# A change to a kernel

A Trainium2 kernel in raw Bass. Each change is traced through the code before it is run; then its result is given, and at the end why.

## The kernel

This version passes the check below. Parts that the changes do not touch are left out, as marked.

~~~python
from contextlib import ExitStack
import numpy as np
import concourse.bass as bass
from concourse import mybir
F32 = mybir.dt.float32
BF16 = mybir.dt.bfloat16
U32 = mybir.dt.uint32
ALU = mybir.AluOpType
ACT = mybir.ActivationFunctionType
AX = mybir.AxisListType.X
P = 128
B, T, D = 4, 256, 256
TT = B * T // P
KD = D // P
CH = 512
NCH = B * T // CH
# ... lines 17 to 31 left out
B_SIZES = {"down": KD * P, "up": D, "router": KD * E1, "sh1": P, "sh2": P, "core": KD * D,
           "w1": sum(HID), "w2": sum(FB1) * P}
L_SIZES = {"q2": 512, "qp2": 512, "k2": 512, "kp2": 512, "v2": 512, "o2": 512,
           "q3": 512, "qp3": 512, "k3": 512, "kp3": 512, "v3": 512, "o3": 512,
           "up3": 2048, "gate3": 2048, "dn3": 2048,
           "router2": KD * (E2 + 1)}
V_SIZES = {"b_up0": 8, "ln1_g": 2, "ln1_b": 2, "ln2_g": 2, "ln2_b": 2, "u": 2,
# ... lines 39 to 45 stand in the diff
        at[name] = (n, size)
        n += size
    return at, n
A_AT, A_N = columns(A_SIZES)
B_AT, B_N = columns(B_SIZES)
L_AT, L_N = columns(L_SIZES)
# ... lines 52 to 59 left out
C_AT, C_N = columns(C_SIZES)
def shape_constants():
    c = np.zeros((P, C_N), np.float32)
    def put(name, a):
        at, n = C_AT[name]
# ... lines 65 to 69 left out
    for hd, paired in ((32, False), (8, True), (16, False)):
# ... lines 71 to 74 left out
        first = d % 2 == 0 if paired else d < hd // 2
# ... lines 76 to 78 left out
        rows = np.zeros((P, r, 4))
# ... lines 80 to 83 left out
        cols = np.zeros((P, r, 32))
# ... lines 85 to 94 left out
def build_decoder(nc, x, ctx, wa, wb, wl, w2f, vec, rowv, const, out):
    es = ExitStack()
    def sb(name, shape, dt=F32):
        return es.enter_context(nc.sbuf_tensor(name, shape, dt))
    def sem(name):
        return es.enter_context(nc.semaphore(name))
    X = sb("X", [P, TT, D])
    H = sb("H", [P, TT, D])
    HT = sb("HT", [P, KD, B * T])
# ... lines 104 to 117 stand in the diff
        return v if k is None else v.rearrange("p (k n) -> p k n", k=k)
    wA = lambda name, k=None: part(WA, A_AT, name, k)
    wB = lambda name, k=None: part(WB, B_AT, name, k)
    wL = lambda name, k=None: part(WA, L_AT, name, k)
    vv = lambda name: part(VEC, V_AT, name)
# ... lines 123 to 126 left out
        return a.rearrange("b (h p) d -> p (b h) d", p=P)
    names = ["x_in0", "x_in1", "ctx_in", "const_in", "a_in", "b_in", "late_in", "ctx_turned", "ctx_copied", "masks_made",
             "stats", "moments", "std", "rstd", "normed", "turned", "turned_out",
             "q_staged", "k_staged", "v_staged", "scores", "row_max", "bias", "exps", "turn_a", "turn_b",
             "copied_a", "copied_b", "pv", "den_inv", "heads_out", "head_tmp", "masked",
# ... lines 132 to 137 stand in the diff
    def link(eng, ins, name):
        done[name] += 1
        ins.then_inc(S[name], 1)
        eng.wait_ge(S[name], done[name])
    def load_all():
        with nc.Block() as block:
            @block.sync
            def _(sp):
                half = TT // 2
                sp.dma_start(X[:, 0:half, :], tok(x)[:, 0:half, :]).then_inc(S["x_in0"], 16)
                sp.dma_start(X[:, half:TT, :], tok(x)[:, half:TT, :]).then_inc(S["x_in1"], 16)
                sp.dma_start(CST[:], const).then_inc(S["const_in"], 16)
                raw = sum(A_SIZES[n] for n in RAW_A)
                last = A_AT["wr"][0]
                sp.dma_start(WA[:, 0:raw], wa[:, 0:raw]).then_inc(S["a_in"], 16)
                sp.dma_start(CX[:], tok(ctx)).then_inc(S["ctx_in"], 16)
                sp.dma_start(VEC[:], vec).then_inc(S["b_in"], 16)
                sp.dma_start(ROW[:], rowv.to_broadcast([P, R_N])).then_inc(S["b_in"], 16)
                sp.dma_start(WA[:, last:A_N], wa[:, raw:]).then_inc(S["b_in"], 16)
                sp.dma_start(WB[:], wb).then_inc(S["b_in"], 16)
    def turn_context():
        with nc.Block() as block:
            @block.vector
            def _(dve):
                dve.tensor_copy(identb[:], ident)
                dve.tensor_scalar(maskb[:], cst("tril"), -1.0, -NEG, ALU.add, ALU.mult)
            @block.tensor
            def _(pe):
                pe.wait_ge(S["ctx_in"], 16)
                for g in range(TT // 2):
                    for k in range(KD):
                        for j in range(2):
                            last = pe.transpose(PS[:, g, k * 256 + j * P:k * 256 + (j + 1) * P],
                                                CX[:, 2 * g + j, k * P:(k + 1) * P], ident)
                    last.then_inc(S["ctx_turned"], 1)
            @block.scalar
            def _(act):
                for g in range(TT // 2):
# ... lines 176 to 182 stand in the diff
            mom = st.enter_context(nc.sbuf_tensor("mom" + tag, [P, TT, 2], F32))
            std = st.enter_context(nc.sbuf_tensor("std" + tag, [P, TT], F32))
            rstd = st.enter_context(nc.sbuf_tensor("rstd" + tag, [P, TT], F32))
            NG = TT // 2
            d = dict(done)
            tbank = (lambda g: 2 * g) if rows is not None else (lambda g: g)
            with nc.Block() as block:
                @block.vector
                def _(dve):
                    def measure(g):
                        if first:
                            dve.wait_ge(S[f"x_in{g // 2}"], 16)
                        if rows is not None:
                            dve.wait_ge(S["o_proj"], d["o_proj"] + 2 * g + 2)
                        if pre is not None:
                            pre(dve, g)
                        for t in (2 * g, 2 * g + 1):
                            dve.bn_stats(stats[:, t, :], src[:, t, :]).then_inc(S["stats"], 1)
# ... lines 201 to 203 left out
                    def apply(g):
# ... lines 205 to 207 left out
                        for t in (2 * g, 2 * g + 1):
                            dve.tensor_scalar(dst[:, t, :], src[:, t, :], mom[:, t, 0:1], rstd[:, t:t + 1],
                                              ALU.subtract, ALU.mult).then_inc(S["normed"], 1)
# ... lines 211 to 216 left out
                def _(act):
# ... lines 218 to 223 left out
                    def copy(g):
                        act.wait_ge(S["turned"], d["turned"] + g + 1)
                        src_ps = PS[:, tbank(g), :].rearrange("p (k n) -> p k n", k=KD)
                        if gain is None:
                            act.activation(dstT(slice(0, KD), g), src_ps, ACT.Copy)
                        else:
# ... lines 230 to 240 stand in the diff
                        def product(g):
                            lhs, rhs, nk = rows
                            for t in (2 * g, 2 * g + 1):
                                for k in range(nk):
                                    last = pe.matmul(PS[:, t, 0:D], lhs(k, t), rhs(k), start=k == 0, stop=k == nk - 1)
                                last.then_inc(S["o_proj"], 1)
                        def turn(g):
                            if first and g == 0:
                                pe.wait_ge(S["const_in"], 16)
                            pe.wait_ge(S["normed"], d["normed"] + 2 * g + 2)
                            for k in range(KD):
                                for j in range(2):
                                    last = pe.transpose(PS[:, tbank(g), k * 256 + j * P:k * 256 + (j + 1) * P],
                                                        dst[:, 2 * g + j, k * P:(k + 1) * P], ident)
                            last.then_inc(S["turned"], 1)
                        for g in range(NG + 2):
                            if rows is not None and g < NG:
                                product(g)
# ... lines 259 to 265 stand in the diff
            v = dst[:, 2 * g:2 * g + 2, :]
            link(dve, dve.tensor_tensor(v, v, PS[:, 2 * g:2 * g + 2, 0:D], ALU.add), "dve_chain")
        return pre
    def add_sums(scale=None):
        def pre(dve, g):
            v = X[:, 2 * g:2 * g + 2, :]
            ps = PS[:, 4 + g, :].rearrange("p (t n) -> p t n", t=2)
            link(dve, dve.tensor_tensor(v, ps, v, ALU.add), "dve_chain")
# ... lines 274 to 280 stand in the diff
        d = dict(done)
        tag = str(nc.next_id())
# ... lines 283 to 297 stand in the diff
                quad = p // 2
                slots = (2 * (p % 2), 2 * (p % 2) + 1)
                return quad, slots, (u * r + quad) % 2
            def steps():
                return [(u, p) for u in range(units) for p in range(npair)]
# ... lines 303 to 305 left out
                    return bb, i + 2
                return None if last else (bb + 1, i + 2 - NU)
            def batches(eng, body):
                body(0, False, True)
                with eng.Fori(1, B - 1) as bb:
# ... lines 311 to 321 stand in the diff
                                n = u * r + q
                                Q = bb * (units * r) + n
                                pool.wait_ge(S["scores"], Q * 2 + (2 * npair - 2 + d["scores"]))
                                pool.tensor_tensor(
                                    KM[:, n % 2], k_of(bb, u).rearrange("p (a t) -> p a t", a=1).to_broadcast([P, 4, T]),
# ... lines 327 to 339 stand in the diff
                def _(pe):
                    pe.nop().then_inc(S["scores"], 2 * npair)
                    pe.nop().then_inc(S["pv"], 2 * npair)
                    pe.nop().then_inc(S["turn_b"], 2)
                    def score(bb, i):
# ... lines 345 to 361 stand in the diff
                                                     start=False, stop=True, skip_group_check=True)
                        last.then_inc(S["scores"], 1)
                    def turn(bb, i):
                        G = bb * NU + i
                        ready = "masked" if softcap is not None else "exps"
                        pe.wait_ge(S[ready], G + ((1 if softcap is not None else 3) + d[ready]))
# ... lines 368 to 375 left out
                    def product(bb, i):
                        u, p = i // npair, i % npair
                        quad, slots, _ = where(u, p)
# ... lines 379 to 381 left out
                        if p == 0:
                            pe.wait_ge(S["v_staged"], bb * (2 * units) + (2 * u + 2 + d["v_staged"]))
                            pe.wait_ge(S["heads_out"], bb * units + (u + 1 + d["heads_out"]))
                        bank = PS[:, 6 + u % 2, :]
                        for n in range(2):
                            for what in range(2):
                                for h in range(2):
                                    s = slots[h]
                                    at = 32 * (s if what == 0 else (s + 2) % 4)
                                    lo = P if causal and n else 0
                                    src = PT[:, i % 2, h, T:width] if n else PT[:, i % 2, h, 0:T]
# ... lines 393 to 396 left out
                        last.then_inc(S["pv"], 1)
# ... lines 398 to 413 left out
                def _(dve):
                    dve.nop().then_inc(S["copied_a"], 1)
                    dve.nop().then_inc(S["heads_out"], 2)
                    def maxima(bb, i):
# ... lines 418 to 425 left out
                        dve.wait_ge(S["scores"], G + (1 + 2 * npair + d["scores"]))
# ... lines 427 to 435 left out
                        dve.tensor_scalar(NB[:, pr], MX[:, pr], -scale, None, ALU.mult).then_inc(S["bias"], 1)
                    def copy(bb, i):
                        G = bb * NU + i
                        dve.wait_ge(S["turn_a"], G + (1 + d["turn_a"]))
                        dve.wait_ge(S["pv"], G + (2 * npair - 1 + d["pv"]))
                        dve.tensor_copy(PT[:, i % 2, 0, 0:width], PS[:, 4, 0:width]).then_inc(S["copied_a"], 1)
                    def normalise(bb, u):
                        U = bb * units + u
                        bank = PS[:, 6 + u % 2, :]
                        dve.wait_ge(S["pv"], (U + 3) * npair + d["pv"])
                        dve.reciprocal(DI[:, u % 2, :], bank[:, T:2 * T]).then_inc(S["den_inv"], 1)
                        dve.wait_ge(S["den_inv"], U + (1 + d["den_inv"]))
                        dst, add = out_of(bb, u)
                        to = dst if add is None else OU[:, u % 2, :]
# ... lines 450 to 454 left out
                        if add is not None:
                            dve.wait_ge(S["heads_out"], U + (3 + d["heads_out"]))
# ... lines 457 to 474 left out
                def _(act):
                    act.nop().then_inc(S["copied_b"], 1)
                    act.nop().then_inc(S["exps"], 2)
                    def exps(bb, i):
# ... lines 479 to 481 left out
                        if softcap is not None:
                            act.wait_ge(S["scores"], G + (1 + 2 * npair + d["scores"]))
# ... lines 484 to 503 left out
                    def copy(bb, i):
                        G = bb * NU + i
                        act.wait_ge(S["turn_b"], G + (3 + d["turn_b"]))
                        act.wait_ge(S["pv"], G + (2 * npair - 1 + d["pv"]))
                        act.activation(PT[:, i % 2, 1, 0:width], PS[:, 5, 0:width], ACT.Copy).then_inc(S["copied_b"], 1)
                    exps(0, 0)
                    exps(0, 1)
                    def batch(bb, last, first=False):
                        for i in range(NU):
                            copy(bb, i)
                            nxt = ahead(bb, i, last)
                            if nxt is not None:
# ... lines 516 to 538 stand in the diff
                    if arrived is not None:
                        pe.wait_ge(*arrived)
                    for n, (a, ap, _, j, c) in enumerate(work):
                        if n >= 2:
                            pe.wait_ge(S["rope_sin"], d["rope_sin"] + n - 1)
                        for half, wt in enumerate((a, ap)):
# ... lines 545 to 548 left out
                    for t in range(TT):
                        if t >= 2:
                            pe.wait_ge(S["v_out"], d["v_out"] + t - 1)
                        for k in range(KD):
                            last = pe.matmul(PS[:, 4 + t % 2, 0:D], HT[:, k, t * P:(t + 1) * P], w["v"][:, k, :],
                                             start=k == 0, stop=k == KD - 1)
# ... lines 555 to 571 stand in the diff
        done["proj"] += len(work)
        done["rope_cos"] += len(work)
# ... lines 574 to 579 stand in the diff
            QT = st.enter_context(nc.sbuf_tensor(f"QT{layer}", [P, nq, B * T], F32))
            KT = st.enter_context(nc.sbuf_tensor(f"KT{layer}", [P, 2, B * T], F32))
            V = st.enter_context(nc.sbuf_tensor(f"V{layer}", [P, TT, D], F32))
            project(w, nq, hd, QT, KT, V, arrived)
            per = nq // 2
            attention(hd, nq, True, scale,
                      q_of=lambda b, u: QT[:, u, bass.ds(b * T, T)],
                      k_of=lambda b, u: KT[:, u // per, bass.ds(b * T, T)],
                      v_of=lambda b, u, n: V[:, 2 * b + n, (u // per) * P:(u // per + 1) * P],
                      out_of=lambda b, u: (QT[:, u, bass.ds(b * T, T)], None), softcap=softcap)
        return st, add_product(X), (lambda k, t: QT[:, k, t * P:(t + 1) * P], lambda k: w["o"][:, k, :], nq)
    def cross_attention(hd, gamma=None):
        attention(hd, 2, False, float(hd) ** -0.5,
                  q_of=lambda b, u: H[:, 2 * b + u, :],
                  k_of=lambda b, u: CX[:, 2 * b + u, :],
                  v_of=lambda b, u, n: CXT[:, n, bass.ds((2 * b + u) * P, P)],
                  out_of=lambda b, u: (X[:, 2 * b + u, :], True), gamma=gamma)
    def quantise_fp4():
# ... lines 598 to 600 left out
        with ExitStack() as st:
            def tmp(name, shape, dt=F32):
                return st.enter_context(nc.sbuf_tensor(name + tag, shape, dt))
# ... lines 604 to 608 left out
            with nc.Block() as block:
                @block.scalar
                def _(act):
# ... lines 612 to 616 left out
                    for g in range(8):
                        act.wait_ge(S["turned"], d["turned"] + g + 1)
                        if g < 4:
                            k, f = g // 2, 4 * (g % 2)
                            dst = wA("up0", KD)[:, k, f * P:(f + 4) * P]
# ... lines 622 to 648 left out
                def _(pe):
                    upT, dnT = wA("upT0", 8), wA("dnT0", KD)
                    for g in range(8):
                        pe.wait_ge(S["dve_mark"], d["dve_mark"] + 1 + g // 4)
                        for j in range(4):
                            if g < 4:
                                src = upT[:, 4 * (g % 2) + j, (g // 2) * P:(g // 2 + 1) * P]
                            else:
                                f = 2 * (g - 4) + j // 2
                                src = dnT[:, j % 2, f * P:(f + 1) * P]
                            last = pe.transpose(PS[:, g, j * P:(j + 1) * P], src, ident)
                        last.then_inc(S["turned"], 1)
# ... lines 661 to 663 left out
    def mlp(n, up, gate, down, mode, bias=None, scales=None, load=None, gates=None):
# ... lines 665 to 667 left out
        with ExitStack() as st:
            def tmp(name, shape, dt=F32):
                return st.enter_context(nc.sbuf_tensor(name + tag, shape, dt))
            AO = tmp("AO", [P, NCH, CH])
            MO = tmp("MO", [P, NCH, CH])
            HO = tmp("HO", [P, NCH, CH])
            with nc.Block() as block:
                if load is not None:
                    @block.sync
                    def _(sp):
                        load(sp, d)
                @block.tensor
                def _(pe):
                    def go_up(i, c):
                        if load is not None and c == 0:
                            pe.wait_ge(S[f"w_slot{i % RING2}"], 16 * (i // RING2 + 1))
                        if i >= 1:
                            name = "mult_out" if two else "act_out"
                            pe.wait_ge(S[name], d[name] + NCH * (i - 1) + c + 1)
# ... lines 687 to 691 left out
                    def go_down(i, c):
                        src, name = (HO, "pool_mark") if gates is not None else (MO, "mult_out") if two else (AO, "act_out")
# ... lines 694 to 738 left out
                    def _(pool):
                        row = rv("b_dn0").rearrange("p (a n) -> p a n", a=1).to_broadcast([P, TT, D])
                        pool.tensor_tensor(X[:], X[:], row, ALU.add).then_inc(S["pool_mark"], 1)
# ... lines 742 to 757 left out
    def mixing():
        tag = str(nc.next_id())
        st = ExitStack()
        def tmp(name, shape, dt=F32):
            return st.enter_context(nc.sbuf_tensor(name + tag, shape, dt))
# ... lines 763 to 766 left out
        RR = tmp("RR", [P, KD, B * T])
# ... lines 768 to 781 left out
        def products(pe, d, n, w, bank, wait=None):
# ... lines 783 to 792 left out
            def _(dve):
                dve.memset(AP_[:, :, :, 0:1], 0.0)
                dve.tensor_scalar(us[:], vv("u"), -float(np.log(1e-8)), None, ALU.add)
# ... lines 796 to 799 left out
            def _(dve):
                link(dve, dve.tensor_tensor(DF[:], cur, prev, ALU.subtract), "dve_chain")
                for n, mu in enumerate(("mu_r", "mu_k", "mu_v")):
                    mix(dve, d, n, mu)
                for m, (j, c) in enumerate(halves):
                    dve.wait_ge(S["act_out"], d["act_out"] + NHV + m + 1)
                    link(dve, dve.tensor_tensor(piece(RR, j, c), piece(RR, j, c), piece(EK, j, c), ALU.mult), "dve_chain")
                for m, (j, c) in enumerate(halves):
                    dve.wait_ge(S["up_ps"], d["up_ps"] + 2 * NHV + m + 1)
                    dve.tensor_tensor(piece(RR, j, c), piece(RR, j, c), PS[:, m, :], ALU.mult)
            @block.tensor
            def _(pe):
                products(pe, d, 0, wA("wr", KD), 0)
                products(pe, d, 1, wA("wk", KD), 4)
                products(pe, d, 2, wA("wv", KD), 0, "act_out")
            @block.scalar
            def _(act):
                for n in range(2):
                    for m, (j, c) in enumerate(halves):
                        act.wait_ge(S["up_ps"], d["up_ps"] + n * NHV + m + 1)
                        act.activation(piece((RR, EK)[n], j, c), PS[:, 4 * n + m, :], ACT.Sigmoid,
                                       **({"bias": us[:, j:j + 1]} if n else {})).then_inc(S["act_out"], 1)
# ... lines 822 to 829 left out
            def _(dve):
                link(dve, dve.tensor_tensor(DF[:], cur, prev, ALU.subtract), "dve_chain")
                for n, mu in enumerate(("cmu_k", "cmu_r")):
                    mix(dve, d, n, mu)
                for m, (j, c) in enumerate(halves):
                    dve.wait_ge(S["act_out"], d["act_out"] + m + 1)
                    dve.tensor_tensor(piece(EK, j, c), piece(EK, j, c), PS[:, m, :], ALU.mult)
            @block.tensor
            def _(pe):
                products(pe, d, 0, wA("ck", KD), 0)
                pe.wait_ge(S["dve_mark"], d["dve_mark"] + 2 * KD)
                for t in range(TT):
                    for k in range(KD):
                        last = pe.matmul(PS[:, 4 + t // 2, (t % 2) * D:(t % 2 + 1) * D], flat(XM[:, 1, k])[:, t * P:(t + 1) * P],
                                         wA("cr", KD)[:, k, :], start=k == 0, stop=k == KD - 1)
                    if t % 2:
                        last.then_inc(S["up_ps"], 1)
            @block.scalar
            def _(act):
                for m, (j, c) in enumerate(halves):
                    act.wait_ge(S["up_ps"], d["up_ps"] + m + 1)
                    act.activation(piece(EK, j, c), PS[:, m, :], ACT.Relu).then_inc(S["act_out"], 1)
                for g in range(TT // 2):
                    act.wait_ge(S["up_ps"], d["up_ps"] + NHV + g + 1)
                    act.activation(N[:, 2 * g:2 * g + 2, :], PS[:, 4 + g, :].rearrange("p (t n) -> p t n", t=2), ACT.Sigmoid)
# ... lines 855 to 869 left out
            def tmp(name, shape, dt=F32):
                return st.enter_context(nc.sbuf_tensor(name + tag, shape, dt))
# ... lines 872 to 888 left out
                def _(act):
                    act.wait_ge(S["dve_mark"], d["dve_mark"] + 1)
                    act.activation(PRB[:], PRB[:], ACT.Exp).then_inc(S["act_mark"], 1)
                    if extra:
                        ps = PS[:, 0, 0:TT * EW].rearrange("p (t e) -> p t e", e=EW)
                        act.activation(G[:, :, E:EW], ps[:, :, E:EW], ACT.Sigmoid).then_inc(S["act_mark"], 1)
                    else:
                        act.wait_ge(S["dve_mark"], d["dve_mark"] + 2)
                        act.activation(LG[:], LG[:], ACT.Exp).then_inc(S["act_mark"], 1)
# ... lines 898 to 931 left out
            def tmp(name, shape, dt=F32):
                return st.enter_context(nc.sbuf_tensor(name + tag, shape, dt))
# ... lines 934 to 962 left out
                def _(sp):
                    sp.dma_start(gate_rows[0:E1, :], GT[0:E1, :]).then_inc(S["gates_sent"], 16)
                    sp.wait_ge(S["gates_sent"], d["gates_sent"] + 16)
                    sp.dma_start(GB[:], gate_rows[0:E1, :].rearrange("(a e) n -> a e n", a=1).to_broadcast([P, E1, B * T])
                                 ).then_inc(S["gates_back"], 16)
# ... lines 968 to 1024 left out
                def _(pool):
                    for i, name in enumerate(("b_up1", "b_core")):
                        row = rv(name).rearrange("p (a n) -> p a n", a=1).to_broadcast([P, TT, D])
                        if i:
                            pool.wait_ge(S["pool_mark"], d["pool_mark"] + 1)
                        pool.tensor_tensor(X[:], X[:], row, ALU.add).then_inc(S["pool_mark"], 1)
# ... lines 1031 to 1063 left out
            def tmp(name, shape, dt=F32):
                return st.enter_context(nc.sbuf_tensor(name + tag, shape, dt))
# ... lines 1066 to 1103 left out
    def wkv_scan():
# ... lines 1105 to 1107 left out
        with ExitStack() as st:
            def tmp(name, shape, dt=F32):
                return st.enter_context(nc.sbuf_tensor(name + tag, shape, dt))
# ... lines 1111 to 1117 left out
            with nc.Block() as block:
                @block.vector
                def _(dve):
# ... lines 1121 to 1144 left out
                    dve.tensor_tensor(A1[:], old(O), EV[:], ALU.subtract).then_inc(S["dve_mark"], 1)
# ... lines 1146 to 1157 left out
                    for g in range(TT // 2):
                        dve.wait_ge(S["turned"], d["turned"] + g + 1)
# ... lines 1160 to 1162 left out
                def _(act):
                    for n, a in enumerate((E2_, A2, A1, E2_)):
                        act.wait_ge(S["dve_mark"], d["dve_mark"] + n + 1)
                        act.activation(a[:], a[:], ACT.Exp).then_inc(S["act_mark"], 1)
                @block.tensor
                def _(pe):
                    pe.wait_ge(S["dve_mark"], d["dve_mark"] + 5)
                    for g in range(TT // 2):
                        for j in range(2):
                            for k in range(KD):
                                last = pe.transpose(PS[:, g, j * D + k * P:j * D + (k + 1) * P],
                                                    A2[:, k * B + g, j * P:(j + 1) * P], ident)
                        last.then_inc(S["turned"], 1)
# ... lines 1176 to 1178 left out
    def ternary(SC):
        d = dict(done)
        tag = str(nc.next_id())
        with ExitStack() as st:
            def tmp(name, shape, dt=F32):
                return st.enter_context(nc.sbuf_tensor(name + tag, shape, dt))
# ... lines 1185 to 1188 left out
            with nc.Block() as block:
                @block.scalar
                def _(act):
                    for j, w in enumerate(mats):
                        if j == 0:
                            act.wait_ge(S["late_in"], 16)
                        if j == 2:
                            act.wait_ge(S["dve_mark"], d["dve_mark"] + 1)
                        act.activation(AB[:, j % 2], w, ACT.Abs).then_inc(S["act_mark"], 1)
                @block.tensor
                def _(pe):
                    pe.wait_ge(S["dve_mark"], d["dve_mark"] + 3)
                    pe.matmul(PS[:, 0, 0:3], cst("ones"), rs[:, 0:3], start=True, stop=True).then_inc(S["pe_mark"], 1)
                @block.vector
                def _(dve):
                    L = lambda ins: link(dve, ins, "dve_chain")
                    for j in range(3):
                        dve.wait_ge(S["act_mark"], d["act_mark"] + j + 1)
                        dve.tensor_reduce(rs[:, j:j + 1], AB[:, j % 2], AX, ALU.add).then_inc(S["dve_mark"], 1)
# ... lines 1208 to 1220 left out
        layernorm(X, H, pre=pre, rows=rows, **norm)
        st.close()
    def layers():
        layernorm(X, H, to_HT, first=True)
        left = self_attention(0, {"q": wA("q0", KD), "qp": wA("qp0", KD), "k": wA("k0", KD), "kp": wA("kp0", KD),
                                  "v": wA("v0", KD), "o": wA("o0", 4)}, 4, 32, D ** -0.5, softcap=50.0,
                              arrived=(S["a_in"], 16))
# ... lines 1228 to 1236 left out
            def _(pool):
                pool.wait_ge(S["b_in"], 64)
        mlp(F0 // P, up=lambda i, k: up0[:, k, i * P:(i + 1) * P], gate=None, down=lambda i: dn0[:, i, :], mode="gelu",
            bias=vv("b_up0"))
        layernorm(X, H, pre=add_sums())
        finish(*mixing())
        with nc.Block() as block:
            @block.sync
            def _(sp):
                sp.dma_start(WA[:, 0:L_N], wl).then_inc(S["late_in"], 16)
# ... lines 1247 to 1261 stand in the diff
        SC = sb("SC", [P, 4])
        ternary(SC)
        layernorm(X, H, to_HT)
        up3, gate3, dn3 = wL("up3", KD), wL("gate3", KD), wL("dn3", 8)
        mlp(F3 // P, up=lambda i, k: up3[:, k, i * P:(i + 1) * P], gate=lambda i, k: gate3[:, k, i * P:(i + 1) * P],
            down=lambda i: dn3[:, i, :], mode="silu", scales=SC)
        with nc.Block() as block:
            @block.vector
            def _(dve):
                for g in range(TT // 2):
                    v = X[:, 2 * g:2 * g + 2, :]
                    ps = PS[:, 4 + g, :].rearrange("p (t n) -> p t n", t=2)
                    dve.scalar_tensor_tensor(v, ps, SC[:, 2:3], v, ALU.mult, ALU.add).then_inc(S["x_added"], 1)
            @block.sync
            def _(sp):
                half = TT // 2
                for h in range(2):
                    sp.wait_ge(S["x_added"], done["x_added"] + 2 * (h + 1))
                    sp.dma_start(tok(out)[:, h * half:(h + 1) * half, :], X[:, h * half:(h + 1) * half, :]
                                 ).then_inc(S["out_done"], 16)
                sp.wait_ge(S["out_done"], 32)
# ... lines 1283 to 1294 left out
def gqa(wq, wk, wv, wo, hd, group, paired):
    if hd == 32:
        order = [2 * (4 * kb + s) + r for kb in range(2) for r in range(2) for s in range(4)]
        cols = np.concatenate([np.arange(h * hd, (h + 1) * hd) for h in order])
        wq, wo = wq[:, cols], wo[cols]
    else:
        cols = np.concatenate([np.arange(h // group * hd, (h // group + 1) * hd) for h in range(D // hd)])
# ... lines 1302 to 1343 left out
~~~

## The check

Each version is built for the chip and then run in the instruction-level simulator with its race detector on. The run must end, and the outputs must be finite and agree with the reference within bounds. A version can fail by a data race, a semaphore race, a deadlock, NaN or inf, wrong values, a read of memory that it has not written, or a refusal by the build. The simulator fills memory that was never written with NaN and refuses most reads of bytes that still belong to an earlier tile.

## Change 1, to the kernel above

~~~diff
--- before.py
+++ after.py
@@ -39,7 +39,9 @@
            "mu_r": 2, "mu_k": 2, "mu_v": 2, "cmu_r": 2, "cmu_k": 2,
            "b_down1": 1, "b_sh1": 1, "b_sh2": 1, "b1": sum(FB1), "b2": E1, "w3": 2, "u3": 2}
 R_SIZES = {"b_dn0": D, "b_up1": D, "b_core": D, "b_router": E1, "gamma": 1}
-HD_OF = {"32": 32, "8": 8, "16": 16}
+PARTS_Q = (0, 0, 1, 0, 1, 2, 1, 2)
+PARTS_K = (0, 1, 0, 2, 1, 0, 2, 1)
+NSTACK = {8: 8, 16: 6}
 def columns(sizes):
     at, n = {}, 0
     for name, size in sizes.items():
@@ -104,14 +106,17 @@
     CX = sb("CX", [P, TT, D])
     CXT = sb("CXT", [P, KD, B * T])
     WA = sb("WA", [P, A_N])
-    WB = sb("WB", [P, B_N])
     VEC = sb("VEC", [P, V_N])
     ROW = sb("ROW", [P, R_N])
     CST = sb("CST", [P, C_N])
     identb = sb("identb", [P, P], BF16)
     maskb = sb("maskb", [P, P], BF16)
+    wb_store = ExitStack()
+    WB = wb_store.enter_context(nc.sbuf_tensor("WB", [P, B_N], F32))
     PS = es.enter_context(nc.psum_tensor("PS", [P, 8, 512], F32))
     gate_rows = nc.dram_tensor("gate_rows", [E2 + 1, B * T], F32, kind="Internal").ap()
+    q_parts, k_parts = (nc.dram_tensor(x, [3, D, B * T], BF16, kind="Internal").ap() for x in ("q_parts", "k_parts"))
+    xq_parts, xk_parts = (nc.dram_tensor(x, [3, TT * P, D], BF16, kind="Internal").ap() for x in ("xq_parts", "xk_parts"))
     def part(store, at, name, k=None):
         a, n = at[name]
         v = store[:, a:a + n]
@@ -132,6 +137,7 @@
              "proj", "proj_rot", "rot_free", "rope_cos", "rope_sin", "rope_sum", "v_proj", "v_out", "o_proj", "x_added",
              "up_ps", "act_out", "down_ps", "gate_ps", "mult_out", "dve_chain", "pool_chain", "act_chain", "pe_mark",
              "dve_mark", "act_mark", "pool_mark", "bias_in", "gates", "gates_sent", "gates_back",
+             "part_h", "rest", "part_m", "part_l", "parts_out", "stacked0", "stacked1", "stacked2", "stacked3",
              "out_done"] + [f"w_slot{j}" for j in range(RING2)] + [f"g_slot{j}" for j in range(RINGG)]
     S = {n: sem(n) for n in names}
     done = dict.fromkeys(names, 0)
@@ -176,7 +182,7 @@
                     act.wait_ge(S["ctx_turned"], g + 1)
                     act.activation(CXT[:, :, g * 256:(g + 1) * 256],
                                    PS[:, g, :].rearrange("p (k n) -> p k n", k=KD), ACT.Copy)
-    def layernorm(src, dst, dstT=None, gain=None, shift=None, first=False, rows=None, pre=None):
+    def layernorm(src, dst, dstT=None, gain=None, shift=None, first=False, rows=None, pre=None, split=None):
         with ExitStack() as st:
             tag = str(nc.next_id())
             stats = st.enter_context(nc.sbuf_tensor("stats" + tag, [P, TT, 6], F32))
@@ -230,11 +236,39 @@
                             for k in range(KD):
                                 act.activation(dstT(k, g), src_ps[:, k, :], ACT.Identity,
                                                bias=shift[:, k:k + 1], scale=gain[:, k:k + 1])
+                    def high(g):
+                        act.wait_ge(S["normed"], d["normed"] + 2 * g + 2)
+                        act.activation(split[0][:, g, 0], dst[:, 2 * g:2 * g + 2, :], ACT.Copy).then_inc(S["part_h"], 1)
+                    def middle(g):
+                        act.wait_ge(S["rest"], d["rest"] + g + 1)
+                        act.activation(split[0][:, g, 1], split[1][:, g], ACT.Copy).then_inc(S["part_m"], 1)
                     for g in range(NG + 2):
                         if g < NG:
                             root(g)
+                        if split is not None and 1 <= g <= NG:
+                            high(g - 1)
+                        if split is not None and g >= 2:
+                            middle(g - 2)
                         if g >= 2 and dstT is not None:
                             copy(g - 2)
+                if split is not None:
+                    @block.gpsimd
+                    def _(pool):
+                        def low(g):
+                            pool.wait_ge(S["part_m"], d["part_m"] + g + 1)
+                            pool.tensor_tensor(split[0][:, g, 2], split[1][:, g], split[0][:, g, 1], ALU.subtract
+                                               ).then_inc(S["part_l"], 1)
+                        for g in range(NG + 1):
+                            if g < NG:
+                                pool.wait_ge(S["part_h"], d["part_h"] + g + 1)
+                                pool.tensor_tensor(split[1][:, g], dst[:, 2 * g:2 * g + 2, :], split[0][:, g, 0], ALU.subtract
+                                                   ).then_inc(S["rest"], 1)
+                            if g:
+                                low(g - 1)
+                    @block.sync
+                    def _(sp):
+                        for g in range(NG):
+                            split[2](sp, g, d)
                 if dstT is not None or rows is not None:
                     @block.tensor
                     def _(pe):
@@ -259,7 +293,8 @@
                             if g >= 2 and dstT is not None:
                                 turn(g - 2)
             for n, k in (("stats", TT), ("moments", TT), ("std", NG), ("rstd", NG), ("normed", TT),
-                         ("turned", NG if dstT is not None else 0), ("o_proj", TT if rows is not None else 0)):
+                         ("turned", NG if dstT is not None else 0), ("o_proj", TT if rows is not None else 0),
+                         *((n, NG if split is not None else 0) for n in ("part_h", "rest", "part_m", "part_l"))):
                 done[n] += k
     def add_product(dst):
         def pre(dve, g):
@@ -274,7 +309,8 @@
         return pre
     def to_HT(k, g):
         return HT[:, k, g * 256:(g + 1) * 256]
-    def attention(hd, units, causal, scale, q_of, k_of, v_of, out_of, softcap=None, gamma=None):
+    def attention(hd, units, causal, scale, q_of, k_of, v_of, out_of, softcap=None, gamma=None,
+                  stack=None):
         r = 32 // hd
         npair = 2 * r
         width = 384 if causal else 512
@@ -283,15 +319,17 @@
         with ExitStack() as st:
             def tmp(name, shape, dt=F32):
                 return st.enter_context(nc.sbuf_tensor(name + tag, shape, dt))
-            QS = tmp("QS", [P, 2, T])
-            KM = tmp("KM", [P, 2, 4, T])
+            if stack is None:
+                QS = tmp("QS", [P, 2, T])
+                KM = tmp("KM", [P, 2, 4, T])
             VM = tmp("VM", [P, 2, 2, r, P])
             PR = tmp("PR", [P, 2, 2, 512])
             PT = tmp("PT", [P, 2, 2, 512])
             MX = tmp("MX", [P, 2, 4])
             NB = tmp("NB", [P, 2, 4])
             DI = tmp("DI", [P, 2, T])
-            OU = tmp("OU", [P, 2, T])
+            if not causal:
+                OU = tmp("OU", [P, 2, T])
             rows = cst(f"rows{hd}", r)
             cols = cst(f"cols{hd}", r)
             def where(u, p):
@@ -311,11 +349,26 @@
                     body(bb, False)
                 body(B - 1, True)
             with nc.Block() as block:
+                if stack is not None:
+                    @block.sync
+                    def _(sp):
+                        stack[3](sp)
                 @block.gpsimd
                 def _(pool):
+                    def values(bb, u, U):
+                        pool.wait_ge(S["pv"], (U + 1) * npair + d["pv"])
+                        for n2 in range(2):
+                            pool.tensor_tensor(
+                                VM[:, u % 2, n2].rearrange("p r (s c) -> p r s c", s=4),
+                                v_of(bb, u, n2).rearrange("p (a s c) -> p a s c", a=1, s=4).to_broadcast([P, r, 4, 32]),
+                                cols.rearrange("p r (a c) -> p r a c", a=1).to_broadcast([P, r, 4, 32]),
+                                ALU.mult).then_inc(S["v_staged"], 1)
                     def batch(bb, last):
                         for u in range(units):
                             U = bb * units + u
+                            if stack is not None:
+                                values(bb, u, U)
+                                continue
                             pool.wait_ge(S["scores"], (U + 1) * npair + d["scores"])
                             pool.tensor_copy(QS[:, u % 2, :], q_of(bb, u)).then_inc(S["q_staged"], 1)
                             for q in range(r):
@@ -327,13 +380,7 @@
                                     rows[:, q, :].rearrange("p (s a) -> p s a", a=1).to_broadcast([P, 4, T]),
                                     ALU.mult).then_inc(S["k_staged"], 1)
                                 if q == 0:
-                                    pool.wait_ge(S["pv"], (U + 1) * npair + d["pv"])
-                                    for n2 in range(2):
-                                        pool.tensor_tensor(
-                                            VM[:, u % 2, n2].rearrange("p r (s c) -> p r s c", s=4),
-                                            v_of(bb, u, n2).rearrange("p (a s c) -> p a s c", a=1, s=4).to_broadcast([P, r, 4, 32]),
-                                            cols.rearrange("p r (a c) -> p r a c", a=1).to_broadcast([P, r, 4, 32]),
-                                            ALU.mult).then_inc(S["v_staged"], 1)
+                                    values(bb, u, U)
                     for bb in range(B):
                         batch(bb, bb == B - 1)
                 @block.tensor
@@ -345,17 +392,23 @@
                         u, p = i // npair, i % npair
                         quad, slots, kb = where(u, p)
                         G = bb * NU + i
-                        if p == 0:
+                        if stack is not None and i == 0:
+                            for name, count in stack[2](bb):
+                                pe.wait_ge(S[name], count)
+                        if p == 0 and stack is None:
                             pe.wait_ge(S["q_staged"], bb * units + (u + 1 + d["q_staged"]))
-                        if p % 2 == 0:
+                        if p % 2 == 0 and stack is None:
                             pe.wait_ge(S["k_staged"], bb * (units * r) + (u * r + quad + 1 + d["k_staged"]))
                         pe.wait_ge(S["exps"], G + (1 + d["exps"]))
                         for h in range(2):
                             bank = PS[:, 2 * (i % 2) + h, :]
                             for m in range(2):
                                 n = P * (m + 1) if causal else T
-                                last = pe.matmul(bank[:, m * T:m * T + n], QS[:, u % 2, m * P:(m + 1) * P],
-                                                 KM[:, kb, slots[h], 0:n], start=True, stop=softcap is not None or not causal,
+                                if stack is None:
+                                    q, k = QS[:, u % 2, m * P:(m + 1) * P], KM[:, kb, slots[h], 0:n]
+                                else:
+                                    q, k = stack[0](bb, u, slots[h], quad, m * P, P), stack[1](bb, u, slots[h], quad, 0, n)
+                                last = pe.matmul(bank[:, m * T:m * T + n], q, k, start=True, stop=softcap is not None or not causal,
                                                  skip_group_check=True)
                                 if causal and softcap is None:
                                     last = pe.matmul(bank[:, m * T + m * P:m * T + (m + 1) * P], identb[:], maskb[:],
@@ -516,23 +569,30 @@
                                 exps(*nxt)
                     batches(act, batch)
             n = B * NU
-            for name, k in (("q_staged", B * units), ("k_staged", B * units * r), ("v_staged", 2 * B * units),
+            for name, k in (("q_staged", B * units if stack is None else 0),
+                            ("k_staged", B * units * r if stack is None else 0), ("v_staged", 2 * B * units),
                             ("scores", n + 2 * npair), ("row_max", 0 if softcap is not None else 2 * n), ("bias", n),
                             ("exps", n + 2), ("turn_a", n), ("turn_b", n + 2), ("copied_a", n + 1),
                             ("copied_b", n + 1), ("pv", n + 2 * npair), ("den_inv", B * units),
                             ("heads_out", B * units + 2), ("masked", n if softcap is not None else 0)):
                 done[name] += k
-    def project(w, nq, hd, QT, KT, V, arrived=None):
+    def project(w, nq, hd, QT, KT, V, arrived=None, split=None, first=None):
         d = dict(done)
         cos = cst(f"cos{hd}", 1)
         sin = cst(f"sin{hd}", 1)
         nchunk = CH // T
         work = [(w["q"], w["qp"], QT, j, c) for j in range(nq) for c in range(NCH)]
         work += [(w["k"], w["kp"], KT, j, c) for j in range(2) for c in range(NCH)]
+        if split is not None:
+            work = [(a, ap, to, j, c) for c in range(NCH) for (a, ap, to, j, c2) in work if c2 == c]
+        NW = len(work) // NCH
         with ExitStack() as st:
             tag = str(nc.next_id())
+            if split is not None:
+                SPL = st.enter_context(nc.sbuf_tensor("SPL" + tag, [P, NW, 3, CH], BF16))
             RC = st.enter_context(nc.sbuf_tensor("RC" + tag, [P, 2, CH], F32))
             RS = st.enter_context(nc.sbuf_tensor("RS" + tag, [P, 2, CH], F32))
+            ROT, REST = RC, RS
             with nc.Block() as block:
                 @block.tensor
                 def _(pe):
@@ -555,17 +615,45 @@
                         last.then_inc(S["v_proj"], 1)
                 @block.vector
                 def _(dve):
+                    if first is not None:
+                        first(dve)
                     for n, (_, _, dst, j, c) in enumerate(work):
                         dve.wait_ge(S["proj"], d["proj"] + n + 1)
+                        if split is not None and n >= 2:
+                            dve.wait_ge(S["part_l"], d["part_l"] + n - 1)
                         ps = lambda half: PS[:, 2 * (n % 2) + half, :].rearrange("p (b t) -> p b t", t=T)
                         tm = lambda a: a[:, n % 2].rearrange("p (b t) -> p b t", t=T)
                         dve.tensor_tensor(tm(RC), ps(0), cos.to_broadcast([P, nchunk, T]), ALU.mult).then_inc(S["rope_cos"], 1)
                         dve.tensor_tensor(tm(RS), ps(1), sin.to_broadcast([P, nchunk, T]), ALU.mult).then_inc(S["rope_sin"], 1)
                         dve.wait_ge(S["rope_cos"], d["rope_cos"] + n + 1)
                         dve.wait_ge(S["rope_sin"], d["rope_sin"] + n + 1)
-                        dve.tensor_tensor(dst[:, j, c * CH:(c + 1) * CH], RC[:, n % 2], RS[:, n % 2], ALU.add)
+                        if split is None:
+                            dve.tensor_tensor(dst[:, j, c * CH:(c + 1) * CH], RC[:, n % 2], RS[:, n % 2], ALU.add)
+                        else:
+                            dve.tensor_tensor(ROT[:, n % 2], RC[:, n % 2], RS[:, n % 2], ALU.add).then_inc(S["rope_sum"], 1)
+                if split is not None:
+                    @block.gpsimd
+                    def _(pool):
+                        for n in range(len(work)):
+                            spl = SPL[:, n % NW]
+                            pool.wait_ge(S["rope_sum"], d["rope_sum"] + n + 1)
+                            pool.wait_ge(S["part_h"], d["part_h"] + n + 1)
+                            pool.tensor_tensor(REST[:, n % 2], ROT[:, n % 2], spl[:, 0], ALU.subtract).then_inc(S["rest"], 1)
+                            pool.wait_ge(S["part_m"], d["part_m"] + n + 1)
+                            pool.tensor_tensor(spl[:, 2], REST[:, n % 2], spl[:, 1], ALU.subtract).then_inc(S["part_l"], 1)
+                    @block.sync
+                    def _(sp):
+                        split(sp, SPL, d)
                 @block.scalar
                 def _(act):
+                    for n in range(len(work) if split is not None else 0):
+                        spl = SPL[:, n % NW]
+                        if n >= NW:
+                            act.wait_ge(S["parts_out"], d["parts_out"] + 16 * NW)
+                        act.wait_ge(S["rope_sum"], d["rope_sum"] + n + 1)
+                        act.activation(spl[:, 0], ROT[:, n % 2], ACT.Copy).then_inc(S["part_h"], 1)
+                        act.wait_ge(S["rest"], d["rest"] + n + 1)
+                        act.activation(spl[:, 1], REST[:, n % 2], ACT.Copy).then_inc(S["part_m"], 1)
                     for t in range(TT):
                         act.wait_ge(S["v_proj"], d["v_proj"] + t + 1)
                         act.activation(V[:, t, :], PS[:, 4 + t % 2, 0:D], ACT.Copy).then_inc(S["v_out"], 1)
@@ -574,6 +662,72 @@
         done["rope_sin"] += len(work)
         done["v_proj"] += TT
         done["v_out"] += TT
+        if split is not None:
+            for name in ("rope_sum", "part_h", "rest", "part_m", "part_l"):
+                done[name] += len(work)
+    def fetch_parts(sp, hd, dst, src, order, name):
+        for base in range(2 if hd == 8 else 1):
+            for j in range(NSTACK[hd]):
+                at = 64 * base + hd * j
+                sp.dma_start(dst(base)[at:at + hd], src(order[j], base)).then_inc(S[name], 16)
+    def stacked_attention(layer, w, nq, hd, scale, arrived=None):
+        st = ExitStack()
+        QT = st.enter_context(nc.sbuf_tensor(f"QT{layer}", [P, nq, B * T], F32))
+        V = st.enter_context(nc.sbuf_tensor(f"V{layer}", [P, TT, D], F32))
+        with ExitStack() as s2:
+            r = 32 // hd
+            nbase = 2 if hd == 8 else 1
+            SQ = s2.enter_context(nc.sbuf_tensor(f"SQ{layer}", [P, D // hd // nbase, B * T], BF16))
+            SK = s2.enter_context(nc.sbuf_tensor(f"SK{layer}", [P, nbase, 4, B * T], BF16))
+            rows = nbase * NSTACK[hd] * hd
+            at0 = dict(done)
+            NR = nbase * NSTACK[hd] * 2 * 16
+            def fetch(sp, c):
+                cs = slice(c * CH, (c + 1) * CH)
+                if hd == 8:
+                    half = lambda a, which, u: a[which, u * P:(u + 1) * P, cs]
+                    q_src = lambda which, u: half(q_parts, which, u).rearrange("(a d) t -> d a t", d=hd)
+                    k_src = lambda which, u: half(k_parts, which, u).rearrange("(s r d) t -> d s r t", r=r, d=hd)[:, :, 0]
+                else:
+                    q_src = lambda which, base: q_parts[which, :, cs].rearrange("(a d) t -> d a t", d=hd)
+                    k_src = lambda which, base: k_parts[which, :, cs].rearrange("(a b d) t -> d a b t", a=4, d=hd)[:, :, 0]
+                fetch_parts(sp, hd, lambda u: SK[:, u, :, cs], k_src, PARTS_K, f"stacked{c}")
+                fetch_parts(sp, hd, lambda u: SQ[:, :, cs], q_src, PARTS_Q, f"stacked{c}")
+            def split(sp, SPL, d):
+                NW = nq + 2
+                for c in range(NCH):
+                    for n in range(NW):
+                        dst, j = (q_parts, n) if n < nq else (k_parts, n - nq)
+                        sp.wait_ge(S["part_l"], d["part_l"] + c * NW + n + 1)
+                        sp.dma_start(dst[:, j * P:(j + 1) * P, c * CH:(c + 1) * CH].rearrange("a p t -> p a t"), SPL[:, n]
+                                     ).then_inc(S["parts_out"], 16)
+                    sp.wait_ge(S["parts_out"], d["parts_out"] + 16 * NW * (c + 1))
+                    if c == 0:
+                        fetch(sp, 0)
+            def zeros(dve):
+                dve.memset(SK[64:128, 0], 0.0)
+                dve.memset(SK[0:64, 1], 0.0)
+            project(w, nq, hd, QT, None, V, arrived, split, zeros if hd == 8 else None)
+            done["parts_out"] += 16 * NCH * (nq + 2)
+            def rest(sp):
+                fetch(sp, 1)
+            def arrivals(bb):
+                c = bb * T // CH if isinstance(bb, int) else 1
+                return [(f"stacked{c}", at0[f"stacked{c}"] + NR)]
+            per = nq // 2
+            def queries(b, u, s, quad, lo, n):
+                blk = s * r + quad if hd == 8 else (4 * u + s) * r + quad
+                return SQ[0:rows, blk, bass.ds(b * T + lo, n)]
+            def keys(b, u, s, quad, lo, n):
+                a = SK[0:rows, u, s] if hd == 8 else SK[0:rows, 0, 2 * u + s // 2]
+                return a[:, bass.ds(b * T + lo, n)]
+            attention(hd, nq, True, scale, q_of=None, k_of=None,
+                      v_of=lambda b, u, n: V[:, 2 * b + n, (u // per) * P:(u // per + 1) * P],
+                      out_of=lambda b, u: (QT[:, u, bass.ds(b * T, T)], None),
+                      stack=(queries, keys, arrivals, rest))
+            for c in range(NCH):
+                done[f"stacked{c}"] += NR
+        return st, add_product(X), (lambda k, t: QT[:, k, t * P:(t + 1) * P], lambda k: w["o"][:, k, :], nq)
     def self_attention(layer, w, nq, hd, scale, softcap=None, arrived=None):
         st = ExitStack()
         if True:
@@ -1247,15 +1401,16 @@
         cross_attention(32, gamma=rv("gamma"))
         layernorm(X, H, to_HT)
         experts1()
+        wb_store.close()
         layernorm(X, H, to_HT)
-        left = self_attention(2, {"q": wL("q2", KD), "qp": wL("qp2", KD), "k": wL("k2", KD), "kp": wL("kp2", KD),
+        left = stacked_attention(2, {"q": wL("q2", KD), "qp": wL("qp2", KD), "k": wL("k2", KD), "kp": wL("kp2", KD),
                                   "v": wL("v2", KD), "o": wL("o2", KD)}, 2, 8, 8 ** -0.5, arrived=(S["late_in"], 16))
         finish(*left)
         cross_attention(16)
         layernorm(X, H, to_HT)
         experts2()
         layernorm(X, H, to_HT, pre=add_sums())
-        left = self_attention(3, {"q": wL("q3", KD), "qp": wL("qp3", KD), "k": wL("k3", KD), "kp": wL("kp3", KD),
+        left = stacked_attention(3, {"q": wL("q3", KD), "qp": wL("qp3", KD), "k": wL("k3", KD), "kp": wL("kp3", KD),
                                   "v": wL("v3", KD), "o": wL("o3", KD)}, 2, 16, 0.25)
         finish(*left, dstT=to_HT)
         wkv_scan()
~~~

### Trace

1. The hunks, in the diff's order.
- `HD_OF` goes; `PARTS_Q`, `PARTS_K` and `NSTACK` come.
- `WB` moves to its own stack, and four Internal DRAM tensors are added (`xq_parts` and `xk_parts` have no printed use).
- Nine semaphores are added.
- `layernorm` gains `split`, with extra ACT, Pool and SP work.
- `attention` gains `stack`: `QS`/`KM` conditional, `OU` only when not causal, a sync stream, `values` factored out, PE operands switched.
- `project` gains `split` and `first`, the buffer `SPL`, and the aliases `ROT, REST = RC, RS`.
- `fetch_parts` and `stacked_attention` are new.
- `layers` closes `wb_store` after `experts1()` and uses `stacked_attention` for layers 2 and 3.

2. `layernorm`'s split. No printed call passes `split=`, and the new `done` entries add 0. Its DMA helper and parts buffers are never entered, so this hunk is inert.

3. Work order in `project`. With nq=2, `work` has 8 items, regrouped by chunk: n=0..3 are q0,q1,k0,k1 of c=0, and n=4..7 the same of c=1. `NW`=4. SP's `dst, j = (q_parts, n) if n < nq else (k_parts, n - nq)` uses that order. `KT` is None, but `dst` is only indexed under `if split is None`.

4. Does reuse of `RC`/`RS` race? Item n=0: DVE writes `RC[0]` and `RS[0]`, waits on both, adds into `ROT[0]` and raises `rope_sum`. ACT rounds it to `spl[:, 0]` and raises `part_h`. Pool waits on both and writes `REST[0]`, which is `RS[0]`; DVE's read of it has finished by `rope_sum`. ACT waits `rest` and writes `spl[:, 1]`; Pool waits `part_m` and writes `spl[:, 2]`.
Item n=2 waits `part_l` ≥ 1, which means item 0's low part is done and, through the chain, every read of slot 0. Item 7 waits for 6, covering item 5. The slots are safe.

5. `SPL` reuse. At n=4, ACT waits `parts_out` ≥ d+64, which is 4 DMAs of 16. Could chunk 1's DMAs fill that count early? SP waits for 64 itself before starting c=1, so only chunk 0 can meet it. Pool's write of `spl[:, 2]` for n=4 follows `part_h` of n=4, hence the same wait. For chunk 1 SP ends with a wait for 128, so `SPL` is not freed under a live DMA. `done["parts_out"] += 16 * NCH * (nq + 2)` adds 128. It agrees.

6. A cycle? ACT's n=4 needs SP, which needs `part_l` 1..4, which need ACT's n=0..3 only. DVE n needs item n-2. V copies by ACT come after all 8 items; PE's V products come after its 8 projections and stall at t=2 until ACT arrives, and nothing in the eight items waits on V. No cycle.

7. DRAM hand-over. The DMA page of the Trainium skill says one queue does not order a DMA that reads what an earlier one wrote; the completion semaphore must be awaited. Here `sp.wait_ge(S["parts_out"], ... 16 * NW * (c + 1))` precedes `fetch(sp, 0)`, and the second such wait precedes `fetch(sp, 1)` in the attention block. Layer 3 rewrites `q_parts` only after layer 2's PE waited for both `stacked` counts. Ordered.

8. Stacked shapes, hd=8. `SQ` is [128,16,1024] and `SK` is [128,2,4,1024]. Eight slices of 8 rows at 64*base fill rows 0..63 and 64..127; source `(a d) t` of 128 rows gives [8,16,512], and `(s r d)` at r index 0 gives [8,4,512]. Both match.
For unit 0, `SK[64:128, 0]` is zero; for unit 1, `SK[0:64, 1]` is zero, so a contraction over 128 rows keeps only its own unit. Memset and DMA ranges are disjoint. Every row of both operands is written, so 0 never meets NaN.
hd=16: 6*16=96 rows, read as `SQ[0:rows]`; rows 96..127 are never read. `SQ` is [128,16,1024], `SK` [128,1,4,1024].

9. Head indices. hd=8: head in the unit is s*4+quad, with key s. hd=16: (4u+s)*2+quad, with key 2u+s//2, which is head//4. Taking one copy per four heads is right only if the K columns repeat over groups of four; `gqa` builds `h // group`, but its calls are left out, so the group size is unseen.

10. Split arithmetic. hd=8 sums eight of nine part products, omitting only low times low; hd=16 sums the six largest. Each omitted term is around 2^-24 relative or smaller. PSUM accumulates in fp32, so values should stay near the former fp32 product.

11. Do the arrival counts match? A fetch issues 2*8*2=32 DMAs for hd=8, and `NR`=512; for hd=16 it is 12, and 192. Layer 2 waits 512; layer 3 waits 512+192=704.
`arrivals(0)` gives chunk 0. Look-ahead from body 0 reaches bb=1 as an int, giving 256//512=0, which is right since tokens 256..511 are in chunk 0. In the loop bb+1 is not an int, giving chunk 1: batch 2 and batch 3 are covered, and chunk 0 was awaited earlier on the same engine. All 512 needed increments must land, so no partial completion meets the wait.

12. Attention's remaining waits. With `stack`, Pool no longer stages q or k, and PE skips `q_staged`/`k_staged` under the same condition; `done` adds 0 for both. `values` keeps `pv` ≥ (U+1)*npair and raises `v_staged` twice per unit, as `product` expects. Score banks 2*(i%2)+h stay gated by `exps` G+1, so PE cannot overwrite banks still being read. Fetch of chunk 1 writes columns 512..1023 while PE reads 0..511.

13. Operand legality. Both matmul operands are bf16 SBUF from partition 0, with N ≤ 256 into fp32 PSUM. Offsets `b * T + lo` reach at most 768+128+128=1024, inside the tensor. The mask matmul with `identb` and `maskb` is unchanged. Pool touches only SBUF. Register-held offsets on PE operands are new; the Trainium skill does not forbid them.

14. `QT` is now output only: all units and batches are written by `normalise` before `add_product`'s matmul reads it. `OU` is read only where `add` is not None, which is the cross case; the printed line `to = dst if add is None else OU` is lazy, but lines 450 to 474 are partly unseen.

15. `WB` is the last printed SBUF allocation of the base, and `SC` comes after the close. Printed later weights come from `wL`, so no printed use of `WB` follows.
Space: attention 2 needs QT 8, V 8, SQ 32, SK 16, VM 8, PR 8, PT 8 and DI 2 KiB, about 90; formerly about 62. `A_N` is unseen, so the total cannot be formed.

16. Weighing. No printed race, cycle or count mismatch was found. The riskiest new access is PE's read of DMA-filled `SQ`/`SK`, closed by `for name, count in stack[2](bb): pe.wait_ge(S[name], count)` with `NR` matching. What is left is the unseen group size, the SBUF total, and the builder's treatment of dynamic PE operands. The forecast is a pass.

Verdict before the run: it passes the check (chance of passing: 79 in 100).

### Result

The version passed the check.

## Why change 1 passed

A near version failed with a data race:

~~~text
RaceCondition: Single-core race (core 0)
WRITE(VM5855) without proper synchronization with prior op READ(SPL5569) that updates parts_out to 80, but this WRITE only waited on parts_out >= 64. The prior op is SDMA packets on HWDGE queue of SP (qSPDynamicHW) engines 0,1,2,3,4,5,6,7,8,9,10,11,12,13,14,15 (#48 on engine 0).
Prior Instruction I-5778 :  SP DMACopy wait:S[part_l]>=5 out=[dt.bfloat16@q_parts_set+512:[[1024, 128], [262144, 3], [1, 512]]] in=[dt.bfloat16@SPL5569_set:[[6144, 128], [512, 3], [1, 512]]] queue=qSPDynamicHW mode=Copy oob_is_err=True cce_op=AluOpType.bypass single_packet=False ant_dge_precooked=True  update:S[parts_out]+=16
[cut]
~~~

From that version to this one:

~~~diff
--- before.py
+++ after.py
@@ -702,6 +702,6 @@
                         sp.dma_start(dst[:, j * P:(j + 1) * P, c * CH:(c + 1) * CH].rearrange("a p t -> p a t"), SPL[:, n]
                                      ).then_inc(S["parts_out"], 16)
+                    sp.wait_ge(S["parts_out"], d["parts_out"] + 16 * NW * (c + 1))
                     if c == 0:
-                        sp.wait_ge(S["parts_out"], d["parts_out"] + 16 * NW)
                         fetch(sp, 0)
             def zeros(dve):
@@ -710,7 +710,5 @@
             project(w, nq, hd, QT, None, V, arrived, split, zeros if hd == 8 else None)
             done["parts_out"] += 16 * NCH * (nq + 2)
-            total = done["parts_out"]
             def rest(sp):
-                sp.wait_ge(S["parts_out"], total)
                 fetch(sp, 1)
             def arrivals(bb):
~~~

The likeliest break was the end of `project`. `SPL` belongs to its `ExitStack`, and `attention` then allocates `VM`. Chunk 1's DMAs read `SPL` asynchronously, so the bytes are free only once those DMAs complete. The passing line is `sp.wait_ge(S["parts_out"], d["parts_out"] + 16 * NW * (c + 1))`, outside `if c == 0`: 64 after chunk 0, 128 after chunk 1, both inside `project`'s block.

The near version waited in `split` only for chunk 0. Its second wait, `sp.wait_ge(S["parts_out"], total)`, stood in `rest`, which runs on SP inside attention's block. It guarded `fetch(sp, 1)` but not the other engines. The message names the prior read: `wait:S[part_l]>=5`, so c=1, n=0, the DMA taking `parts_out` from 64 to 80. The write of `VM5855` had waited only for 64. The writer's instruction is cut; likely it is the multiply in `values` on Pool, whose 64 likely comes through ACT's wait at `n >= NW`.

The deciding rule is in the message and agrees with the Trainium skill's DMA page: only the full completion count shows that a DMA is finished. That leaving a block orders the other engines after SP's wait rests on unprinted builder behaviour, consistent with the pass.

The trace in hindsight. The forecast was right, and for the right cause. Step 5 decided it: "For chunk 1 SP ends with a wait for 128, so `SPL` is not freed under a live DMA", the very fault of the near version. One step there is false in a name: step 14 speaks of "`add_product`'s matmul", but the matmul that reads `QT` is the one in `product` of `layernorm`, fed by the returned lambda, and `add_product` only adds `PS`; its conclusion stands. Recounted: 4 DMAs of 16 make 64, two chunks 128; 32 fetches make 512, 12 make 192, together 704; the space list sums to 90 KiB against 62. Step 9's head grouping rested on left-out `gqa` calls, step 14 partly on left-out lines of `normalise`, and step 15's total on an unseen `A_N`. The pass settles, for the build and simulator, the group size, the space and the register-held PE operands of step 13; no run on a chip is shown.

To carry over. When a scoped SBUF buffer is the source of DMAs, check that the wait for the last DMA's full count stands before the scope closes. A wait placed later on the issuing queue orders that queue's fetch but not another engine's write into the reused bytes.
